# A change to a kernel

A Trainium2 kernel in raw Bass. Each change is traced through the code before it is run; then its result is given, and at the end why.

## The inputs

The reference program's inputs, by name, type and shape:

~~~text
L0_attn_hidden_states: float32 [1, 2048, 512]
L0_attn_w_in: float32 [1284, 512]
L0_attn_conv_w: float32 [768, 4]
L0_attn_conv_b: float32 [768]
L0_attn_A_log: float32 [4]
L0_attn_D: float32 [4]
L0_attn_dt_bias: float32 [4]
L0_attn_w_out: float32 [512, 512]
L0_attn_ln1_w: float32 [512]
L0_attn_ln2_w: float32 [512]
L0_attn_gate_w: float32 [1792, 512]
L0_attn_up_w: float32 [1792, 512]
L0_attn_down_w: float32 [512, 1792]
L0_ffn_qweight: int32 [512, 512]
L0_ffn_scales: float32 [512, 8]
L0_ffn_zeros: float32 [512, 8]
L0_ffn_lora_A: float32 [16, 512]
L0_ffn_lora_B: float32 [512, 16]
L0_ffn_bias: float32 [512]
~~~

## The kernel

This version passes the check below. Parts that the changes do not touch are left out, as marked.

~~~python
import itertools
from contextlib import ExitStack
import concourse.bass as bass
from concourse import mybir
ALU = mybir.AluOpType
ACT = mybir.ActivationFunctionType
F32 = mybir.dt.float32
F16 = mybir.dt.float16
BF16 = mybir.dt.bfloat16
I32 = mybir.dt.int32
AX_X = mybir.AxisListType.X
P = 128
# ... lines 13 to 23 left out
def build(nc, x_in, w_in_t, conv_w, conv_b, a_log, d_skip, dt_bias, w_out_t, ln1_w, ln2_w,
          gate_t, up_t, down_t, q_t, scales_t, zeros_t, lora_a, lora_b_t, bias, out):
    T, DM = x_in.shape
    KB = DM // P
# ... lines 28 to 34 left out
    INTER = gate_t.shape[1]
# ... lines 36 to 38 left out
    CH = ST // P
    NCH = T // P
    PAIR = 2 * P
    NP = INTER // PAIR
    NC = 4
# ... lines 44 to 46 left out
    with ctx:
        def sb(name, shape, dt=F32):
            return ctx.enter_context(nc.sbuf_tensor(name, shape, dt))
        def sem(name):
            return ctx.enter_context(nc.semaphore(name))
        w_ffn = [sb(f"w_ffn{p}", [P, KB, DM], F16) for p in range(2)]
        w_in = [sb(f"w_in{p}", [P, KB, NPROJ], F16) for p in range(2)]
        w_out = sb("w_out", [P, H, DM])
        raw_gu = sb("raw_gu", [P, 2, KB, PAIR])
        raw_d = sb("raw_d", [P, 2, DM])
        xs = sb("xs", [P, NCH, DM])
# ... lines 58 to 72 left out
        x_t = sb("x_t", [P, CH, DM])
        x_half = x_t[:, :, :].rearrange("p j n -> p (j n)").bitcast(F16)
        w_gu = [x_half[:, 2048 * p:2048 * (p + 1)].rearrange("p (g k n) -> p g k n", g=2, k=KB) for p in range(2)]
        n0 = sb("n0", [P, DM])
        hn = sb("hn", [P, DM])
        h2n = sb("h2n", [P, DM])
        n1 = sb("n1", [P, DM])
        n0_p, hn_p, h2n_p = (sb(name, [P, 2, DM], F16) for name in ("n0_p", "hn_p", "h2n_p"))
        x2 = sb("x2", [P, 2, DM])
        junk = sb("junk", [P, DM], BF16)
# ... lines 83 to 87 left out
        S = sb("S", [P, 2, H, P])
# ... lines 89 to 119 left out
        q_raw = early.bitcast(I32)[:, 0:KB, DM:2 * DM]
        wf = early[:, KB:2 * KB, DM:2 * DM]
# ... lines 122 to 127 left out
        zt, sc, w_rows, sel_rows = (early[:, n, 0:DM] for n in range(4))
        nT32 = [n_T[:, 2 * s * KB * P:2 * (s + 1) * KB * P].bitcast(F32).rearrange("p (k t) -> p k t", k=KB) for s in range(2)]
        cT_all = raw_gu[:, :, :, :].rearrange("p g k n -> p (g k n)").bitcast(F16)
        cT = [cT_all[:, 1024 * s:1024 * (s + 1)].rearrange("p (a k t) -> p a k t", a=2, k=KB) for s in range(NC)]
        o_t = [x_t[:, s, :] for s in range(NC)]
# ... lines 133 to 141 left out
        hb = sb("hb", [P, DM])
# ... lines 143 to 158 left out
        d_f = sb("d_f", [P, 1])
# ... lines 160 to 187 left out
        a_all = sb("a_all", [P, NT])
        ncs = sb("ncs", [P, 2, NT])
        sp = sb("sp", [P, 6, NT])
        wv = sb("wv", [P, 2, H])
        PS = ctx.enter_context(nc.psum_tensor("PS", [P, 8, 512], F32))
        B_P = (0, 1, 2)
        B_TA, B_TB, B_G, B_CS, B_YT, B_SS = range(2, 8)
        W_IN_PIECES = (slice(DI, DI + 2 * P), slice(DI + 2 * P, NPROJ), slice(0, DI))
        W_BANKS = ((4, 5), (6, 7))
        B_MAX = 6
        MAX_AT = (0, 2 * P)
        SLOTS = ((0, 1, 2), (3, 4), (5, 6, 7), (8, 9))
        NPL = CB + ZB
# ... lines 201 to 206 stand in the diff
            return (h2n if c < CH and c % 2 else hn)[:, :]
        def hn_parts(c):
            return ((hn_p, n0_p, h2n_p, hn_p)[c] if c < CH else hn_p)[:, :, :]
        def bank(b):
            return PS[:, b, :]
        def heads(b):
            return PS[:, b, :].rearrange("p (h q) -> p h q", h=H)
        def chunk_of(t, c):
            return t[:, bass.ds(c, 1), :].rearrange("p o n -> p (o n)")
        def tokens_of(t, c):
            return t[:, :, :, bass.ds(c * P, P)]
        s_x = [sem(f"s_x{j}") for j in range(CH)]
        s_q = [sem(f"s_q{k}") for k in range(KB)]; s_la = sem("s_la"); s_small = sem("s_small"); s_hb = sem("s_hb"); s_head = sem("s_head")
        s_win = [sem(f"s_win{k}") for k in range(KB)]; s_wout = sem("s_wout"); s_raw = sem("s_raw")
        s_o = [sem(f"s_o{k}") for k in range(NC)]
# ... lines 222 to 224 left out
        s_cT = [sem(f"s_cT{k}") for k in range(NC)]
# ... lines 226 to 249 left out
        e_gated_lo, e_down, e_acc, e_w_gu0, e_w_gu1d, e_w_hi, e_fold, e_mk = (
            sem(n) for n in "e_gated_lo e_down e_acc e_w_gu0 e_w_gu1d e_w_hi e_fold e_mk".split())
        e_scx, e_wscale, e_dsx, e_descale, e_c_var, e_c_rstd, e_c_scale = (
            sem(n) for n in "e_scx e_wscale e_dsx e_descale e_c_var e_c_rstd e_c_scale".split())
        e_cn_hi, e_cn_lo, e_cffn, e_c_bias, e_out, e_c_bn = (
            sem(n) for n in "e_cn_hi e_cn_lo e_cffn e_c_bias e_out e_c_bn".split())
        W_HI_G = [4 * p - 1 for p in range(NP)]
# ... lines 257 to 288 left out
        NU = (NP - 1) * 4
        UNITS = [(p, x, u) for p in range(1, NP)
# ... lines 291 to 294 left out
        DOWNS = [(0, c) for c in range(2 * CH, NCH)] + [(p, c) for p in range(1, NP - 1) for c in range(NCH)]
# ... lines 296 to 334 left out
        def p_bank(m, idx):
            return bank((7 * m + idx) % N_P)
# ... lines 337 to 340 left out
        def _(sp_):
            def load_x(c, j):
                sp_.dma_start(x_t[:, j, :], x_in[bass.ds(c * P, P), :]).then_inc(s_x[j], 16)
            q_v = q_t.rearrange("(k p) n -> p k n", p=P)
            w_in_v = w_in_t.rearrange("(k p) n -> p k n", p=P)
            def load_q(k):
                sp_.dma_start(q_raw[:, k, :], q_v[:, k, :]).then_inc(s_q[k], 16)
            load_x(0, 0)
            load_q(0)
            sp_.wait_ge(e_wzero, 1)
            sp_.dma_start(sc[0:NG, :], scales_t).then_inc(s_la, 16)
            sp_.wait_ge(e_wzero, 2)
            sp_.dma_start(w_rows[R_LORA:R_LORA + RANK, :], lora_b_t).then_inc(s_la, 16)
            load_q(1)
            load_x(1, 1)
            sp_.dma_start(hb[:, :], bias.broadcast_to([P, DM])).then_inc(s_hb, 16)
# ... lines 357 to 360 left out
            for k in range(KB):
                sp_.dma_start(raw_in[:, k, :], w_in_v[:, k, :]).then_inc(s_win[k], 16)
            sp_.dma_start(w_out[:, :, :], w_out_t.rearrange("(h p) n -> p h n", p=P)).then_inc(s_wout, 16)
            sp_.dma_start(cb[:, :], conv_b).then_inc(s_small, 16)
            sp_.dma_start(dsk[:, :], d_skip.broadcast_to([P, H])).then_inc(s_small, 16)
            sp_.dma_start(dtb[:, :], dt_bias.broadcast_to([P, H])).then_inc(s_small, 16)
            sp_.dma_start(ln2[:, :], ln2_w).then_inc(s_small, 16)
            gate_v = gate_t.rearrange("(k p) f -> p k f", p=P)
            up_v = up_t.rearrange("(k p) f -> p k f", p=P)
            def load_pair(p):
                cols = bass.ds(p * PAIR, PAIR)
                if p > 1:
                    sp_.wait_ge(e_w_gu1d, p * 2 - 1)
                sp_.dma_start(raw_gu[:, 0, :, :], gate_v[:, :, cols]).then_inc(s_raw, 16)
                sp_.dma_start(raw_gu[:, 1, :, :], up_v[:, :, cols]).then_inc(s_raw, 16)
                if p > 1:
                    sp_.wait_ge(e_w_gu1d, p * 2)
                sp_.dma_start(raw_d[:, :, :], down_t[cols, :].rearrange("(b p) n -> p b n", p=P)).then_inc(s_raw, 16)
            def across(dst, src, done):
                out_ = dst.rearrange("p a k t -> p (a k) t")
                sp_.dma_start_transpose(out_, src.rearrange("p a n -> p (a n)")).then_inc(done, 16)
            def t0(c):
                sp_.wait_ge(e_n0_lo, c - NF + 1)
                sp_.wait_ge(e_ffn, c - 1)
                across(nT[c % 2], n0_p[:, :, :], s_n0T)
            def t1(c):
                sp_.wait_ge(e_hn_lo, c + 1)
                across(tokens_of(h2, c), hn_parts(c), s_h1[c] if c < CH else s_hT)
            def t2(c):
                sp_.wait_ge(e_h2_lo, c + 1)
                sp_.wait_ge(e_proj, (c // CH + 1) * NPL)
                across(tokens_of(h2, c), h2n_p[:, :, :], s_h2T)
            def next_x(c):
                if c + CH < NCH:
                    sp_.wait_ge(e_x1, c + 1)
# ... lines 396 to 409 left out
            sp_.wait_ge(e_cv, NPC)
            load_pair(0)
            for c in range(NCH):
# ... lines 413 to 415 left out
                if c == 3 * CH + 1:
                    sp_.wait_ge(e_w_gu1d, 2)
# ... lines 418 to 421 left out
                    t1(a)
                    next_x(a)
            t2(NCH - 1)
            for p in range(2, NP):
                load_pair(p)
            def c_t(c):
                sp_.wait_ge(e_cn_lo, c + 1)
                if c >= NC:
                    sp_.wait_ge(e_cffn, c - NC + 1)
                across(cT[c % NC], c_np[c % NC], s_cT[c % NC])
            for c in range(NC):
                c_t(c)
            for c in range(NCH):
# ... lines 435 to 443 stand in the diff
            def chain(ins):
                n_self[0] += 1
                ins.then_inc(e_pool, 1)
                po.wait_ge(e_pool, n_self[0])
            def rsqrt(dst, src):
                return po.tensor_tensor(dst, src, mhalf[:, 0:src.shape[-1]], ALU.pow)
            def shift(dst, r, mean):
                return po.tensor_scalar(dst, r, mean, -1.0, ALU.mult, ALU.mult)
            def ln0(c, j):
                po.wait_ge(e_x_var, c + 1)
                rsqrt(r0[:, c:c + 1], mv0[:, c, 2:3]).then_inc(e_x_rstd, 1)
                po.wait_ge(e_x_rstd, c + 1)
                shift(b0[:, c:c + 1], r0[:, c:c + 1], mv0[:, c, 0:1]).then_inc(e_x_scale, 1)
            def xb(c, j):
# ... lines 458 to 460 left out
                po.dma_start(x_t[:, j, :], hb[:, :], accum_op=ALU.add).then_inc(s_xb[c % 2], 16)
# ... lines 462 to 466 left out
            def scan_c(c, j):
                cols = slice(j * P, (j + 1) * P)
                s = (c // CH) % 2
                po.wait_ge(e_ecs, c + 1)
                po.wait_ge(e_G, c + 1)
                po.tensor_tensor(xbc[s][:, 2:CB, cols], xbc[s][:, 2:CB, cols], ecs[:, j % 2, :, :], ALU.mult).then_inc(e_Cdec, 1)
            def scan_d(c, j):
# ... lines 474 to 476 left out
                po.tensor_tensor(S[:, j % 2, :, :], S[:, j % 2, :, :], d_diag[:, :, :], ALU.add).then_inc(e_SD, 1)
            def rms2(c, j):
                po.wait_ge(e_ssq, c + 1)
                po.tensor_scalar(ms[:, c:c + 1], ssq[:, c:c + 1], DOWN / DM, EPS * DOWN, ALU.mult, ALU.add).then_inc(e_ms, 1)
# ... lines 481 to 483 left out
                po.dma_start(chunk_of(xs, c), x2[:, j % 2, :], accum_op=ALU.add).then_inc(s_acc[c % 2], 16)
# ... lines 485 to 529 left out
            ln1_chain(5, 1)
            ln0(6, 2)
            xb(6, 2)
            ln0(7, 3)
            xb(7, 3)
            ln1_chain(6, 2)
            ln0(8, 0)
            xb(8, 0)
            ln1_chain(7, 3)
            ln0(9, 1)
            scan_c(0, 0)
            scan_d(0, 0)
            def step(c):
                a = c + 2 * CH
# ... lines 544 to 550 stand in the diff
                if a + 2 < NCH:
                    ln0(a + 2, (a + 2) % CH)
                early_sums = c in (3 * CH, 3 * CH + 1)
# ... lines 554 to 566 stand in the diff
                    po.wait_ge(e_tlo, 4 * (q - 1) + r_ + 1)
            def t_op(q, n):
                t1, t3, t2_, t4 = (t_sum(q, r_) for r_ in range(4))
                def whole(dst, low, odd):
                    chain(po.tensor_tensor(dst, t_part(q, 0, low, odd), t_part(q, 1, low, odd), ALU.add))
                if n == 0:
                    po.wait_ge(s_h2T, T_SEEN[q] * 16)
                    if q == 0:
                        po.wait_ge(e_hn_lo, NCH)
                        po.wait_ge(s_n0T, (NCH - NF) * 16)
                        po.wait_ge(s_hT, (NCH - CH) * 16)
                    t_ready(q, T1)
                    whole(t1, 0, 0)
                elif n == 1:
# ... lines 581 to 599 left out
            def s_adds(p):
# ... lines 601 to 606 left out
                po.tensor_tensor(s_tmp[0], a21, a22, ALU.add).then_inc(e_sadd, 1)
# ... lines 608 to 612 left out
            def x_add(d):
# ... lines 614 to 618 left out
                else:
                    po.wait_ge(e_acc, c + 1)
                po.wait_ge(e_ev, d + 1)
                po.dma_start(chunk_of(xs, c), d_tmps[d % 3], accum_op=ALU.add).then_inc(s_acc[d % 3], 16)
# ... lines 623 to 629 left out
            def unit(m):
                p, n = UNITS[m][0], m % 4
                ds = downs_of(m)
                for d in ds:
                    x_add(d)
                if p + 1 < NP and n == 2:
# ... lines 636 to 641 left out
            def c_bias(c):
                po.wait_ge(e_cn_hi, c + 1)
                po.tensor_tensor(chunk_of(xs, c), chunk_of(xs, c), hb[:, :], ALU.add).then_inc(e_c_bias, 1)
# ... lines 645 to 655 left out
            for c in range(NCH):
                c_bias(c)
                if c + NC < NCH:
                    c_norm(c + NC, c % NC)
        @block.scalar
        def _(ac):
# ... lines 662 to 672 left out
            def tc0(c):
# ... lines 674 to 676 left out
                ac.activation(nT32[c % 2].rearrange("p k t -> p (k t)"), bank(B_TA), ACT.Copy).then_inc(e_n0T, 1)
            def hi1(c, j):
# ... lines 679 to 687 left out
                for dst in (hn_of(c), hn_parts(c)[:, 0, :]):
                    last = ac.activation(dst, chunk_of(xs, c), ACT.Identity, scale=r1[:, c, 1:2], bias=b1[:, c, 1:2])
# ... lines 690 to 695 left out
            def renorm(c):
                if c > 0:
                    ac.wait_ge(e_x2, c)
                ac.activation(n1[:, :], chunk_of(xs, c), ACT.Identity, scale=r1[:, c, 0:1], bias=b1[:, c, 0:1]).then_inc(e_n1, 1)
# ... lines 700 to 702 left out
            def scan1(c, j):
# ... lines 704 to 707 left out
                ac.activation(tm[:, s, :, :], PS[:, B_TB, 0:2 * P].rearrange("p (a t) -> p a t", a=2), ACT.Copy).then_inc(e_xB_T, 1)
# ... lines 709 to 748 left out
            def conv_pre(b):
# ... lines 750 to 753 left out
                ac.activation(pre[:, w, NTAP - 1:], bank(PLAN["proj", 0, b][0]), ACT.Copy).then_inc(e_conv, 1)
                ac.wait_ge(e_conv, b + 1)
                ac.activation(hist[:, b, :], pre[:, w, ST:], ACT.Copy).then_inc(e_hist, 1)
            def conv_post(b):
                ac.wait_ge(*taps_done(b))
                ac.activation(xbc[0][:, b, :], bank(B_CONV[b]), ACT.Identity, scale=d_ih[:, :], bias=cb[:, b:b + 1])
                if b > 0:
                    ac.wait_ge(e_xbc, b)
                ac.activation(th[:, 0, :], bank(B_CONV[b]), ACT.Tanh, scale=d_ih[:, :], bias=cb[:, b:b + 1]).then_inc(e_tanh, 1)
            def conv(i, b):
                w = b % 2
                src = bank(PLAN["proj", i, b][0])
# ... lines 766 to 780 left out
            def tanh_z(i, h):
# ... lines 782 to 784 left out
                ac.activation(th[:, 1, :], bank(PLAN["proj", i, CB + h][0]), ACT.Tanh, scale=d_ih[:, :]).then_inc(e_tanh_z, 1)
# ... lines 786 to 858 left out
            def prologue():
                conv_pre(0)
                hi1(4, 0)
                for k in range(KB):
                    ac.activation(w_ffn[0][:, k, :], wf[:, k, :], ACT.Copy, scale=sw[:, 0:1]).then_inc(e_fhi, 1)
# ... lines 864 to 942 left out
            def hi_st(p, x, part):
                cols = slice(x * P, (x + 1) * P)
                g, u, s_ = w_st[x]
                if part == 0:
                    ac.wait_ge(e_norm, p)
                    first = ac.activation(g[:, 0, :, :], raw_gu[:, 0, :, cols], ACT.Copy)
                    if x == 0:
                        first.then_inc(e_w_hi, 1)
                    return ac.activation(u[:, 0, :, :], raw_gu[:, 1, 2:4, cols], ACT.Copy)
                if part == 1:
                    ac.wait_ge(e_sadd, p * 4)
                    ac.activation(s_[:, 0, 0, :, :], s_tmp[0][:, :, cols], ACT.Copy)
                    return ac.activation(s_[:, 0, 1, :, :], s_tmp[1][:, :, cols], ACT.Copy)
                return ac.activation(s_[:, 0, 2:4, :, :], s34[:, :, :, cols], ACT.Copy)
# ... lines 957 to 1014 left out
            def evict(d):
                p = DOWNS[d][0]
                ac.wait_ge(e_dn, d + 1)
                if d >= 3:
                    ac.wait_ge(*added(d - 3))
                else:
                    ac.wait_ge(*x2_added(NCH - 2))
                    ac.wait_ge(*x2_added(NCH - 1))
                ac.activation(d_tmps[d % 3], bank(d_bank(d)), ACT.Copy, scale=d_d[:, p % 3:p % 3 + 1]).then_inc(e_ev, 1)
            def gate_a(p, n):
# ... lines 1025 to 1029 left out
                ac.activation(gt[:, n % 2, :], bank(gu_bank(p, n, 0)), ACT.Tanh, scale=dgh[:, 0:1]).then_inc(e_tanh_g, 1)
# ... lines 1031 to 1049 left out
            gate_a(0, EARLY_GU + 3)
            for part in range(3):
                st_b(1, part)
            gate_b(0, EARLY_GU + 3)
            def weight_work(p, n, part):
                if n == 0 and p > 1:
                    st_b(p, part)
                elif p + 1 < NP:
                    if n == 2:
                        norm(p + 1, part)
                    if n == 3 and (part > 0 or p > 1):
                        st_a(p + 1, part)
            def unit(m):
                p, n = UNITS[m][0], m % 4
# ... lines 1064 to 1075 stand in the diff
                if m == 0:
                    ac.wait_ge(e_gated_lo, 2 * NS)
                    dn_hi(1)
                if n != 2:
                    weight_work(p, n, 0)
                if len(ds) > 1:
                    evict(ds[1])
                weight_work(p, n, 0 if n == 2 else 1)
                if len(ds) > 2:
                    evict(ds[2])
                weight_work(p, n, 1 if n == 2 else 2)
                if m == NU - 1:
                    c_hi(0, 0)
                if len(ds) > 2:
                    evict(ds[3])
# ... lines 1091 to 1097 left out
            def c_hi(c, k):
                if c == NC - 1:
                    ac.wait_ge(*added(max(d for d in range(N_D) if d % 3 == 2)))
                ac.wait_ge(e_c_scale, c + 1)
                if c >= NC:
                    ac.wait_ge(s_cT[k], (c // NC) * 16)
                for dst in (c_n[k], c_np[k][:, 0, :]):
                    last = ac.activation(dst, chunk_of(xs, c), ACT.Identity, scale=rC[:, c:c + 1], bias=bC[:, c:c + 1])
# ... lines 1106 to 1109 left out
            c_hi(NC - 1, NC - 1)
            hi_s(NU - 1, 1)
            for c in range(NC, NCH):
                c_hi(c, c % NC)
        @block.vector
        def _(ve):
# ... lines 1116 to 1136 left out
            def stats(src, mv, stat, e_link, base, e_ve):
                link(ve.bn_stats(stat, src), e_link, base + 1)
                link(ve.bn_aggr(mv[:, 0:2], stat), e_link, base + 2)
                if mv.shape[-1] > 3:
                    ve.tensor_scalar(mv[:, 2:3], mv[:, 1:2], EPS, None, ALU.add)
                    ve.tensor_scalar(mv[:, 3:4], mv[:, 1:2], (1.0 + EPS) * DOWN, EPS * EPS * DOWN, ALU.mult, ALU.add).then_inc(e_ve, 1)
                else:
                    ve.tensor_scalar(mv[:, 2:3], mv[:, 1:2], EPS, DOWN, ALU.add, ALU.mult).then_inc(e_ve, 1)
# ... lines 1145 to 1151 left out
            def ffn_weight(k):
# ... lines 1153 to 1155 left out
                chain(ve.scalar_tensor_tensor(wf[:, k, :], bank(s_), LORA_SCALE, q_raw[:, k, :], ALU.mult, ALU.mult))
                ve.scalar_tensor_tensor(wf[:, k, :], bank(z), LORA_SCALE, wf[:, k, :], ALU.mult, ALU.add).then_inc(e_wf, 1)
# ... lines 1158 to 1162 left out
            def max_row(n):
                ve.wait_ge(e_maxT, n + 1)
                ve.tensor_reduce(mx1[:, n:n + 1], PS[0:1, B_MAX, MAX_AT[n]:MAX_AT[n] + P], AX_X, ALU.max).then_inc(e_max1, 1)
            def ffn_lo():
                for k in range(KB):
                    ve.wait_ge(e_fhi, k + 1)
                    ve.scalar_tensor_tensor(w_ffn[1][:, k, :], wf[:, k, :], sw[:, 0:1], w_ffn[0][:, k, :],
# ... lines 1170 to 1175 left out
            def both_scales():
                ve.wait_ge(e_all, 2)
                chain(ve.tensor_copy(mxa[:, :], PS[:, B_MAX, :].rearrange("p (n q) -> p n q", q=MAX_AT[1])[:, :, P]))
# ... lines 1179 to 1181 left out
            def small_scales():
                chain(ve.tensor_scalar(d_f[:, :], pw[:, 0:1], 0.5 * 2.0 ** -W_TOP / ACT_SCALE, None, ALU.mult))
# ... lines 1184 to 1193 left out
            def w_in_lo(n):
                ve.wait_ge(e_whi, n + 1)
                piece = W_IN_PIECES[n]
                for k in range(KB):
                    last = ve.scalar_tensor_tensor(w_in[1][:, k, piece], raw_in[:, k, piece], lsw[:, k:k + 1], w_in[0][:, k, piece],
# ... lines 1199 to 1206 left out
            def lo0(c, j):
                ve.wait_ge(e_n0_hi, c + 1)
                lo(n0_p, n0[:, :]).then_inc(e_n0_lo, 1)
# ... lines 1210 to 1216 left out
            def x1_stats(c, j, b):
                ve.wait_ge(e_ffn, c + 1)
                ve.wait_ge(*biased(c))
                link(ve.scalar_tensor_tensor(chunk_of(xs, c), bank(b), 0.5 / ACT_SCALE if c < NF else d_f[:, :], x_t[:, j, :], ALU.mult, ALU.add),
                     e_x1, c + 1)
                stats(chunk_of(xs, c), mv1[:, c, :], st6[:, 1, :], e_x1_bn, c * 2, e_x1_var)
            def cut_decay(i, k):
                base = i * 3
                rows = PS[:, B_TB, ROW_AT:ROW_AT + P]
                if k == 0:
                    ve.wait_ge(e_cs_col, i + 1)
                    ve.tensor_copy(cs_b[0:K_CS, :], rows[0:K_CS]).then_inc(e_cs_cut, 1)
                    ve.tensor_scalar(ncs[:, i % 2, :], PS[:, B_TB, COL_AT:COL_AT + NT], -1.0, None, ALU.mult).then_inc(e_ncs, 1)
# ... lines 1230 to 1242 left out
            def scan1(c, j):
# ... lines 1244 to 1248 left out
                for h in range(H):
                    last = ve.scalar_tensor_tensor(S[:, s, h, :], heads(B_G)[:, h, :], dt[:, (c // CH) % 2, j * H + h:j * H + h + 1], Ld[:, h, :],
                                                   ALU.mult, ALU.mult)
                last.then_inc(e_S, 1)
            def gate_y(c, j):
                cols = slice(j * P, (j + 1) * P)
# ... lines 1255 to 1257 left out
                y = szs[(c // CH) % 2][:, :, cols]
                ve.scalar_tensor_tensor(y, heads(B_YT), d_ih[:, :], y, ALU.mult, ALU.mult).then_inc(e_y, 1)
            def advance(c, j):
# ... lines 1261 to 1263 left out
                for h in range(H):
                    last = ve.scalar_tensor_tensor(state[:, h, :], state[:, h, :], ecs[:, s, h, P - 1:P], heads(B_SS)[:, h, :],
                                                   ALU.mult, ALU.add)
                last.then_inc(e_state, 1)
            def residual2(c, j):
# ... lines 1269 to 1272 left out
                ve.tensor_tensor(x2[:, j % 2, :], n1[:, :], bank(PLAN["w", c][0]), ALU.add).then_inc(e_x2, 1)
            def taps(i, b, beside=None):
# ... lines 1275 to 1277 left out
                for k in range(NTAP - 1):
                    if k > 0:
                        ve.wait_ge(e_tapx, base + k)
                    ins = ve.scalar_tensor_tensor(xbc[i % 2][:, b, :], pre[:, w, k:k + ST], cw[:, b, k:k + 1], xbc[i % 2][:, b, :],
                                                  ALU.mult, ALU.add)
# ... lines 1283 to 1285 left out
            def silu(i, b):
                ve.wait_ge(e_tanh, i * CB + (b + 1))
                ve.scalar_tensor_tensor(xbc[i % 2][:, b, :], th[:, 0, :], 1.0, xbc[i % 2][:, b, :], ALU.add, ALU.mult).then_inc(e_xbc, 1)
            def silu_z(i, h):
                ve.wait_ge(e_tanh_z, i * ZB + (h + 1))
                ve.scalar_tensor_tensor(szs[i % 2][:, h, :], th[:, 1, :], 1.0, bank(PLAN["proj", i, CB + h][0]), ALU.add, ALU.mult).then_inc(e_sz, 1)
# ... lines 1292 to 1309 left out
            def bound_row(p):
                ve.wait_ge(e_maxT, 2 + p + 1)
                chain(ve.tensor_reduce(mr[:, :], PS[0:3, mx_bank(p), 0:P], AX_X, ALU.max))
# ... lines 1313 to 1315 left out
            def scale_read(p):
                ve.wait_ge(e_all, 2 + p + 1)
                scale_link(p, itertools.count(1))(ve.tensor_copy(mxa3[:, :], PS[:, mx_bank(p), P:P + 3]))
# ... lines 1319 to 1324 left out
            def lo_gu(x):
                cols = slice(x * P, (x + 1) * P)
                for g in range(2):
                    last = ve.scalar_tensor_tensor(w_gu[1][:, g, :, cols], raw_gu[:, g, :, cols], sw3[:, g:g + 1], w_gu[0][:, g, :, cols],
# ... lines 1329 to 1341 left out
            def lo_g(x):
                cols = slice(x * P, (x + 1) * P)
                g = w_st[x][0]
                return ve.tensor_tensor(g[:, 1, :, :], raw_gu[:, 0, :, cols], g[:, 0, :, :], ALU.subtract)
            def lo_sums(x):
                cols = slice(x * P, (x + 1) * P)
                g, u, s_ = w_st[x]
                for n in range(2):
                    ve.tensor_tensor(s_[:, 1, n, :, :], s_tmp[n][:, :, cols], s_[:, 0, n, :, :], ALU.subtract)
                ve.tensor_tensor(s_[:, 1, 2:4, :, :], s34[:, :, :, cols], s_[:, 0, 2:4, :, :], ALU.subtract)
                return ve.tensor_tensor(u[:, 1, :, :], raw_gu[:, 1, 2:4, cols], u[:, 0, :, :], ALU.subtract)
# ... lines 1353 to 1365 left out
            def t_los(q, *rows):
                for r_ in rows:
                    t_lo(q, r_)
            def softplus(i, k):
# ... lines 1370 to 1375 left out
                if k == 0:
                    ve.wait_ge(e_dt_mm, i + 1)
                    both = PS[:, B_TB, DT_AT:DT_AT + 2 * NT].rearrange("p (c a h) -> p c a h", c=CH, a=2)
                    ve.scalar_tensor_tensor(four(v), both[:, :, 1, :], d_i[:, :], rep(dtb), ALU.mult, ALU.add).then_inc(e_spx, 1)
                    ve.wait_ge(e_spx, base + 1)
                    ve.scalar_tensor_tensor(four(v), both[:, :, 0, :], d_i[:, :], four(v), ALU.mult, ALU.add).then_inc(e_spx, 1)
# ... lines 1382 to 1387 left out
                elif k == 3:
                    ve.wait_ge(e_sp_exp, i + 1)
                    ve.tensor_scalar(s1, u, 2.0, None, ALU.add).then_inc(e_spx, 1)
# ... lines 1391 to 1402 left out
                elif k < 14:
                    ve.wait_ge(e_spx, base + k)
                    ve.scalar_tensor_tensor(q, q, 1.0 / (13 - 2 * (k - 8)), s2, ALU.add, ALU.mult).then_inc(e_spx, 1)
                elif k == 14:
                    ve.wait_ge(e_spx, base + 14)
                    ve.scalar_tensor_tensor(q, q, 1.0, s1, ALU.add, ALU.mult).then_inc(e_spx, 1)
                elif k == 15:
                    ve.tensor_scalar(v, v, 0.0, None, ALU.max).then_inc(e_spx, 1)
                elif k == 16:
                    ve.wait_ge(e_spx, base + 16)
                    ve.scalar_tensor_tensor(dt[:, i % 2, :], q, 2.0, v, ALU.mult, ALU.add).then_inc(e_spx, 1)
# ... lines 1414 to 1425 left out
            def prologue():
                lo1(4, 0)
                ffn_lo()
                prep0(7, 3)
                softplus(0, 0)
                softplus(0, 1)
                softplus(0, 2)
                lo0(6, 2)
                for k in range(3, 18):
                    softplus(0, k)
                silu(0, 0)
                w_in_lo(2)
                lo1(5, 1)
# ... lines 1439 to 1447 stand in the diff
                lo1(6, 2)
                prep0(8, 0)
                taps(0, 5)
                x1_stats(7, 3, PLAN["f", 7][0])
                silu(0, 4)
                lo0(8, 0)
                silu_z(0, 0)
                silu(0, 5)
                silu_z(0, 1)
                prep0(9, 1)
                weights(0, 0)
                silu_z(0, 2)
                scan1(0, 0)
                lo1(7, 3)
                silu_z(0, 3)
            def step(c):
# ... lines 1464 to 1489 left out
                if a + 1 < NCH:
                    lo0(a + 1, (a + 1) % CH)
# ... lines 1492 to 1503 left out
                if c == 3 * CH:
                    t_los(0, 0, 1, 2, 3)
# ... lines 1506 to 1549 left out
                if c == 3 * CH + 2:
                    t_los(1, 0, 1, 2, 3)
# ... lines 1552 to 1589 left out
            def gate_up(p, n):
# ... lines 1591 to 1595 left out
                link(ve.scalar_tensor_tensor(gt[:, w, :], gt[:, w, :], 1.0, bank(gu_bank(p, n, 0)), ALU.add, ALU.mult), e_silu_g, s + 1)
                ve.scalar_tensor_tensor(gp[:, w, :], gt[:, w, :], GATED_SCALE, bank(gu_bank(p, n, 1)), ALU.mult, ALU.mult).then_inc(e_gated, 1)
# ... lines 1598 to 1606 left out
            def down(i):
                for t in range(CH):
                    c = i * CH + t
                    ve.wait_ge(e_down, c + 1)
                    ve.scalar_tensor_tensor(xs[:, c, :], bank(4 + t), d_d[:, 0:1], xs[:, c, :], ALU.mult, ALU.add).then_inc(e_acc, 1)
            def finish_a(m):
# ... lines 1613 to 1615 left out
                ve.wait_ge(e_tanh_g, 2 * NS + 2 * m + 2)
                ve.scalar_tensor_tensor(th_s[1], th_s[1], 1.0, u4, ALU.add, ALU.mult).then_inc(e_silu_g, 1)
            def finish_b(m):
                k = m % 2
                ve.wait_ge(e_silu_g, 2 * NS + 2 * m + 2)
                ve.scalar_tensor_tensor(c22[k], th_s[1], GATED_SCALE, c22[k], ALU.mult, ALU.mult).then_inc(e_gated, 1)
            def lo_s(m, ab):
                p, x, u = UNITS[m]
                hi, lo_ = (m_of(p, x)[:, a, 2 * u + ab, :] for a in range(2))
                ve.wait_ge(e_gated_hi, 2 * NS + 2 * m + ab + 1)
                ve.tensor_tensor(lo_, (c22 if ab else u3)[m % 2], hi, ALU.subtract).then_inc(e_gated_lo, 1)
            def unit(m):
                p, n, k = UNITS[m][0], m % 4, m % 2
                base = 7 * m
# ... lines 1630 to 1645 stand in the diff
                    descale(p + 1)
                ve.wait_ge(e_tanh_g, 2 * NS + 2 * m + 1)
                ve.scalar_tensor_tensor(th_s[0], th_s[0], 1.0, c11, ALU.add, ALU.mult).then_inc(e_silu_g, 1)
                if m == NU - 1:
                    tail(0)
                ve.wait_ge(e_gu, 2 * NS + base + 4)
                ve.wait_ge(e_add, base + 2)
                ve.tensor_tensor(u3[k], u2, p_bank(m, IP7), ALU.add).then_inc(e_add, 1)
                if n == 0:
                    st_b(p)
                    dn_lo(p)
                if p + 1 < NP:
                    if n == 1:
                        bound_g(p + 1, 0)
                        bound_g(p + 1, 1)
                        bounds(p + 1)
                if m == NU - 1:
                    tail(1)
                ve.wait_ge(e_gu, 2 * NS + base + 5)
                ve.tensor_tensor(u4, u2, p_bank(m, IP5), ALU.add).then_inc(e_add, 1)
                ve.wait_ge(e_add, base + 3)
                ve.tensor_tensor(c22[k], u3[k], p_bank(m, IP5), ALU.add).then_inc(e_add, 1)
                if p + 1 < NP and n == 3:
                    if m > 3:
# ... lines 1670 to 1677 stand in the diff
                if m == NU - 1:
                    tail(2)
                    c_lo(0, 0)
                ve.wait_ge(e_gu, 2 * NS + base + 6)
                ve.wait_ge(e_add, base + 4)
                ve.tensor_tensor(u4, u4, p_bank(m, IP3), ALU.add).then_inc(e_add, 1)
                if m == NU - 1:
                    tail(3)
                    c_lo(1, 1)
                ve.wait_ge(e_gu, 2 * NS + base + 7)
                ve.tensor_tensor(u3[k], u3[k], p_bank(m, IP4), ALU.subtract).then_inc(e_add, 1)
                if p + 1 < NP and n == 1 and m > 1:
                    bound_row(p + 1)
            def tail(t):
                ve.wait_ge(e_down, 2 * CH + t + 1)
                ve.wait_ge(*added(DOWNS.index((NP - 2, t))))
                link(ve.scalar_tensor_tensor(chunk_of(xs, t), bank(tail_bank(t)), d_d[:, (NP - 1) % 3:(NP - 1) % 3 + 1], chunk_of(xs, t), ALU.mult, ALU.add),
                     e_acc, 2 * CH + t + 1)
                c_stats(t, t)
            def c_stats(c, k):
                stats(chunk_of(xs, c), mvC[:, c, :], st6[:, k % 2, :], e_c_bn, c * 2, e_c_var)
            def c_lo(c, k):
                ve.wait_ge(e_cn_hi, c + 1)
                lo(c_np[k], c_n[k]).then_inc(e_cn_lo, 1)
            def c_out(c, k):
                ve.wait_ge(e_cffn, c + 1)
# ... lines 1704 to 1710 stand in the diff
            descale(1)
            gate_lo(0, EARLY_GU)
            gate_up(0, EARLY_GU + 1)
            gate_lo(0, EARLY_GU + 1)
            down(0)
            st_g(1)
            st_a(1)
            gate_up(0, EARLY_GU + 2)
            gate_lo(0, EARLY_GU + 2)
            t_los(2, 0, 1)
            down(1)
            t_los(2, 2, 3)
            gate_up(0, EARLY_GU + 3)
# ... lines 1724 to 1728 left out
            lo_s(NU - 1, 0)
            lo_s(NU - 1, 1)
# ... lines 1731 to 1735 left out
            for c in range(NCH):
                while done < min(c + NC + 1, NCH):
                    c_lo(done, done % NC)
                    done += 1
                c_out(c, c % NC)
# ... lines 1741 to 1743 left out
        def _(pe):
            def product(out_, lhs, rhs, n_k, first=True, last=True):
                todo = [(k, a, b) for k in range(n_k) for a, b in PARTS]
                for n, (k, a, b) in enumerate(todo):
                    ins = pe.matmul(out_, lhs(a, b, k), rhs(a, b, k), start=first and n == 0, stop=last and n == len(todo) - 1)
                return ins
            def ffn_parts(k):
                s_, z = W_BANKS[k % 2]
                cols = slice(k * P, (k + 1) * P)
                if k >= 2:
                    pe.wait_ge(e_wf, k - 1)
                pe.matmul(bank(s_), sel_rows[:, cols], sc[:, :], start=True, stop=True)
                if k == 0:
                    pe.wait_ge(e_zs, 1)
                pe.matmul(bank(z), sel_rows[:, cols], w_rows[:, :], start=True, stop=True).then_inc(e_parts, 1)
            def f(c):
# ... lines 1760 to 1764 left out
                product(bank(b), lambda a, b, k: nT[c % 2][:, a, k, :], lambda a, b, k: w_ffn[b][:, k, :], KB).then_inc(e_ffn, 1)
            def proj(i, q):
                b, freed = PLAN["proj", i, q]
                at = DI + q * P if q < CB else (q - CB) * P
                tokens = slice(i * ST, (i + 1) * ST)
# ... lines 1770 to 1779 left out
                product(bank(b), lambda a, b, k: w_in[b][:, k, at:at + P], lambda a, b, k: h2T[a][:, k, tokens], KB).then_inc(e_proj, 1)
            def steps(i):
# ... lines 1782 to 1785 left out
                for j in range(CH):
                    at, tokens = DT_AT + j * 2 * H, slice((i * CH + j) * P, (i * CH + j + 1) * P)
                    for k in range(KB):
                        pe.matmul(PS[:, B_TB, at:at + 2 * H], h2T[0][:, k, tokens], w_dt[:, k, :], start=k == 0, stop=False)
                    for k in range(KB):
                        last = pe.matmul(PS[:, B_TB, at:at + H], h2T[1][:, k, tokens], w_dt[:, k, 0:H], start=False, stop=k == KB - 1)
                last.then_inc(e_dt_mm, 1)
            def csm(i):
# ... lines 1794 to 1796 left out
                pe.matmul(PS[:, B_TB, COL_AT:COL_AT + NT], tri[:, :], dA[:, 0, 0:NT], start=True, stop=True)
                pe.matmul(PS[0:K_CS, B_TB, ROW_AT:ROW_AT + P], dA[:, :, :].rearrange("p r n -> p (r n)")[:, 0:K_CS], tri[:, :],
                          start=True, stop=True).then_inc(e_cs_col, 1)
            def s1(c):
                i, j = divmod(c, CH)
                cols = slice(j * P, (j + 1) * P)
# ... lines 1803 to 1813 left out
                for n in range(2):
                    last = pe.transpose(PS[:, B_TB, n * P:(n + 1) * P], xbc[i % 2][:, n, cols], ident[:, :])
# ... lines 1816 to 1822 left out
            def s1_bc(c):
                i, j = divmod(c, CH)
                cols = slice(j * P, (j + 1) * P)
# ... lines 1826 to 1829 left out
                pe.matmul(heads(B_G), xbc[i % 2][:, 1, cols], xbc[i % 2][:, 2:CB, cols], start=True, stop=True).then_inc(e_G, 1)
# ... lines 1831 to 1837 left out
            def s2_state(c, j):
                s = j % 2
                cols = slice(j * P, (j + 1) * P)
# ... lines 1841 to 1843 left out
                for h in range(H):
                    last = pe.matmul(heads(B_YT)[:, h, :], state[:, h, :], xbc[(c // CH) % 2][:, 2 + h, cols], start=False, stop=h == H - 1)
# ... lines 1846 to 1852 left out
            def w(c):
# ... lines 1854 to 1859 left out
                for h in range(H):
                    last = pe.matmul(bank(b), y[:, h, (c % CH) * P:(c % CH + 1) * P], w_out[:, h, :], start=h == 0, stop=h == H - 1)
                last.then_inc(e_wo, 1)
            def conv_taps(b):
# ... lines 1864 to 1866 left out
                for k in range(NTAP):
                    last = pe.matmul(bank(B_CONV[b]), dw[:, b, k, :], pre[:, b % 2, k:k + ST], start=k == 0, stop=k == NTAP - 1)
# ... lines 1869 to 1889 left out
            def bound_turn(p):
                pe.wait_ge(e_max, 2 + p + 1)
                if p < 2:
                    pe.wait_ge(*PLAN["mx", p][1])
                elif p == 2:
                    pe.wait_ge(e_acc, 2 * CH)
                else:
                    pe.wait_ge(e_wscale, p)
                b = PLAN["mx", p][0] if p < 2 else B_MX
                pe.transpose(PS[0:3, b, 0:P], mx3[:, :], ident[:, :]).then_inc(e_maxT, 1)
            def bound_spread(p):
                b = PLAN["mx", p][0] if p < 2 else B_MX
                pe.wait_ge(e_max1, 2 + p + 1)
                pe.matmul(PS[:, b, P:P + 3], ones3[:, :], mdg[:, :], start=True, stop=True).then_inc(e_all, 1)
            def step(c):
                i, j = divmod(c, CH)
# ... lines 1906 to 1918 stand in the diff
                    proj(i + 1, SLOTS[j][0])
                    if j == 0:
                        steps(i + 1)
                    if j == 2 and c < 2 * CH:
                        csm(i + 1)
                else:
                    gate_up(0, j)
                if c == 2 * CH + 2:
                    bound_spread(0)
                w(c)
                if c == 2 * CH + 2:
                    csm(i + 1)
                if c == NCH - 1:
                    bound_turn(1)
# ... lines 1933 to 1935 left out
            def keep_warm(n):
                for _ in range(n):
                    pe.matmul(bank(B_SS), junk[:, 0:P], junk[:, :], start=True, stop=True)
            def first_t0(c):
# ... lines 1940 to 1942 left out
                for k in range(KB):
                    last = pe.transpose(PS[:, B_TA, k * P:(k + 1) * P], n0[:, k * P:(k + 1) * P], ident[:, :])
                last.then_inc(e_n0_tr, 1)
            def first_f(c):
# ... lines 1947 to 1949 left out
                for k in range(KB):
                    if c == 0:
                        pe.wait_ge(e_wf, k + 1)
                    last = pe.matmul(bank(B_P[c % 2]), nT32[c % 2][:, k, :], wf[:, k, :], start=k == 0, stop=k == KB - 1)
                last.then_inc(e_ffn, 1)
            def max_turn(n):
                pe.wait_ge(e_max, n + 1)
                pe.transpose(PS[0:1, B_MAX, MAX_AT[n]:MAX_AT[n] + P], mx[:, n:n + 1], ident[:, :]).then_inc(e_maxT, 1)
            def max_spread(n):
                pe.wait_ge(e_max1, n + 1)
                pe.matmul(PS[:, B_MAX, MAX_AT[n] + P:MAX_AT[n] + P + 1], tri[0:1, :], mx1[0:1, n:n + 1], start=True, stop=True).then_inc(e_all, 1)
# ... lines 1961 to 1989 left out
            def gate_up(p, n):
# ... lines 1991 to 2007 left out
                for g in range(2):
                    last = product(bank(gu_bank(p, n, g)), lambda a, b, kb: w_gu[b][:, g, kb, x * P:(x + 1) * P],
                                   lambda a, b, kb: h2T[a][:, kb, i * ST:(i + 1) * ST], KB)
# ... lines 2011 to 2013 left out
            def gated_product(b, p, c):
                i, t = divmod(c, CH)
                cols = slice(t * P, (t + 1) * P)
                pe.wait_ge(e_w_gu1d, p * 2 + 2)
                pe.wait_ge(*tile_lo(p, i))
                return product(bank(b), lambda a, b_, kb: m_of(p, kb)[:, a, i, cols], lambda a, b_, kb: w_dn[p % 2][:, b_, kb, :], 2)
            def down(i):
                for t in range(CH):
                    n = i * CH + t
                    if n - (CH - 1) > 0:
                        pe.wait_ge(e_acc, n - (CH - 1))
# ... lines 2025 to 2034 left out
            def down_in_unit(d):
                if d < 2:
                    pe.wait_ge(e_acc, 2 * CH)
# ... lines 2038 to 2040 left out
            def seventh(m, idx):
# ... lines 2042 to 2051 left out
                else:
                    pe.wait_ge(e_acc, 2 * CH)
# ... lines 2054 to 2062 left out
                product(p_bank(m, idx), lambda a, b, k: lhs(a, k), lambda a, b, k: rhs(b, k), 2).then_inc(e_gu, 1)
            def unit(m):
# ... lines 2065 to 2069 left out
                ds = downs_of(m)
                seventh(m, IP1)
                if p + 1 < NP and m % 4 == 2:
                    bound_spread(p + 1)
                seventh(m, IP2)
                down_in_unit(ds[0])
# ... lines 2076 to 2080 left out
                if len(ds) > 2:
                    down_in_unit(ds[1])
                if m == NU - 1:
                    down_tail(0)
                seventh(m, IP7)
                if len(ds) > 1:
                    down_in_unit(ds[len(ds) // 2])
                if m == NU - 1:
                    down_tail(1)
                seventh(m, IP5)
                if len(ds) > 2:
                    down_in_unit(ds[3])
                if m == NU - 1:
                    down_tail(2)
# ... lines 2095 to 2103 stand in the diff
                elif t < CH:
                    pe.wait_ge(e_acc, 2 * CH + t)
                elif t < CH + 2:
                    pe.wait_ge(e_ev, N_D)
                elif t == CH + 2:
                    pe.wait_ge(e_acc, 2 * CH + CH)
                elif t == CH + 3:
                    pe.wait_ge(e_add, 7 * NU)
                else:
                    pe.wait_ge(e_acc, 2 * CH + t - 3)
                gated_product(tail_bank(t), NP - 1, t).then_inc(e_down, 1)
            def c_f(c, k):
# ... lines 2116 to 2122 stand in the diff
                down_tail(t)
            for c in range(NCH):
                c_f(c, c % NC)
                if N_LEAD + c < NCH:
                    down_tail(N_LEAD + c)
def kernel(L0_attn_hidden_states, L0_attn_w_in, L0_attn_conv_w, L0_attn_conv_b, L0_attn_A_log, L0_attn_D,
           L0_attn_dt_bias, L0_attn_w_out, L0_attn_ln1_w, L0_attn_ln2_w, L0_attn_gate_w, L0_attn_up_w,
           L0_attn_down_w, L0_ffn_qweight, L0_ffn_scales, L0_ffn_zeros, L0_ffn_lora_A, L0_ffn_lora_B, L0_ffn_bias):
    import numpy as np
    import concourse.bacc as bacc
    from concourse.bass_utils import run_bass_kernel_spmd
    x = np.asarray(L0_attn_hidden_states)
    def columns(v):
        return np.asarray(v).reshape(-1, P).T
# ... lines 2137 to 2164 left out
~~~

## The check

Each version is built for the chip and then run in the instruction-level simulator with its race detector on. The run must end, and the outputs must be finite and agree with the reference within bounds. A version can fail by a data race, a semaphore race, a deadlock, NaN or inf, wrong values, a read of memory that it has not written, or a refusal by the build. The simulator fills memory that was never written with NaN and refuses most reads of bytes that still belong to an earlier tile. The race detector takes semaphore waits and drains, with what follows from them, as order. Queue order serves between TensorE's matmuls and transposes, except in the row-tile case below; on another engine it does not order a compute instruction's write after an earlier compute instruction's read, whatever the distance. It also counts as data races, when nothing orders them, two engines on one PSUM bank and 32-partition quadrant, reads included; two matmuls from different row tiles of one tiling mode into one bank and quadrant; and two Pool instructions in which different Q7 cores both read or both write the same 16 partitions, the cores being counted from each operand's start partition. A wait on an engine's compute instruction covers its earlier compute instructions. Most reads of SBUF or PSUM bytes last written under another tensor's name are refused, padding included.

## Change 1, to the kernel above

~~~diff
--- before.py
+++ after.py
@@ -201,6 +201,7 @@
         DT_AT, COL_AT, ROW_AT = 2 * P, 2 * P + 32, 3 * P
         ORDERS = ((0, 1, 2, 4, 5, 6, 3, 7), tuple(range(2 * NS)))
         EARLY_GU = 4
+        HALF_COLS = (slice(0, DM // 2), slice(DM // 2, DM))
         def order_of(p):
             return ORDERS[min(p, 1)]
         def hn_of(c):
@@ -435,9 +436,14 @@
                 if c + NC < NCH:
                     c_t(c + NC)
                 sp_.wait_ge(e_out, c + 1)
-                sp_.dma_start(out[bass.ds(c * P, P), :], o_t[c % NC]).then_inc(s_o[c % NC], 16)
+                if c < NCH - 1:
+                    sp_.dma_start(out[bass.ds(c * P, P), :], o_t[c % NC]).then_inc(s_o[c % NC], 16)
+                else:
+                    for n, cols in enumerate(HALF_COLS):
+                        sp_.wait_ge(e_out, c + n + 1)
+                        sp_.dma_start(out[bass.ds(c * P, P), cols], o_t[c % NC][:, cols]).then_inc(s_o[c % NC], 16)
             for k in range(NC):
-                sp_.wait_ge(s_o[k], 16 * (NCH // NC))
+                sp_.wait_ge(s_o[k], 16 * (NCH // NC + (k == (NCH - 1) % NC)))
         @block.gpsimd
         def _(po):
             n_self = [0]
@@ -544,7 +550,8 @@
                 if a < NCH:
                     ln1_chain(a, a % CH)
                 if c + 1 < NCH:
-                    scan_c(c + 1, (c + 1) % CH)
+                    if c != 2 * CH + 3:
+                        scan_c(c + 1, (c + 1) % CH)
                     scan_d(c + 1, (c + 1) % CH)
                 if a + 1 < NCH:
                     xb(a + 1, (a + 1) % CH)
@@ -554,13 +561,15 @@
                 if early_sums:
                     sums(c)
                 rms2(c, c % CH)
+                if c == 2 * CH + 2:
+                    scan_c(c + 2, (c + 2) % CH)
                 if not early_sums:
                     sums(c)
             def sums(c):
                 for n in T_EARLY.get(c, ()):
                     t_op(n // N_TOP, n % N_TOP)
             N_TOP = 8
-            T_EARLY = {2 * CH + 2: range(0, 4), 2 * CH + 3: range(4, 8), 3 * CH: range(8, 12),
+            T_EARLY = {2 * CH + 2: range(0, 3), 2 * CH + 3: range(3, 8), 3 * CH: range(8, 12),
                        3 * CH + 1: range(12, 16), 3 * CH + 2: range(16, 20)}
             def t_ready(q, r_):
                 if q > 0:
@@ -1064,12 +1073,15 @@
                 ds = downs_of(m)
                 if m > 0:
                     hi_s(m - 1, 0)
+                if m == 4:
+                    evict(ds[0])
                 copy_p1(m)
                 if m > 0:
                     hi_s(m - 1, 1)
                 if m == 3:
                     st_a(p + 1, 0)
-                evict(ds[0])
+                if m != 4:
+                    evict(ds[0])
                 tanh_s(m, 0)
                 if m == 1:
                     t_his(3, 0, 1, 2, 3)
@@ -1439,9 +1451,9 @@
                 silu(0, 1)
                 for k in range(4):
                     cut_decay(0, k)
+                lo0(7, 3)
                 taps(0, 3)
                 x1_stats(6, 2, PLAN["f", 6][0])
-                lo0(7, 3)
                 silu(0, 2)
                 taps(0, 4)
                 silu(0, 3)
@@ -1630,16 +1642,19 @@
                 if m > 0:
                     finish_a(m - 1)
                     finish_b(m - 1)
+                if m > 0 and m != 3:
                     lo_s(m - 1, 0)
                 ve.wait_ge(e_p1, m + 1)
                 ve.wait_ge(e_gu, 2 * NS + base + 2)
                 ve.tensor_tensor(c11, p1s, p_bank(m, IP2), ALU.add).then_inc(e_add, 1)
-                if m > 0:
+                if m > 0 and m != 3:
                     lo_s(m - 1, 1)
                 ve.wait_ge(e_gu, 2 * NS + base + 3)
                 ve.tensor_tensor(u2, p1s, p_bank(m, IP6), ALU.add).then_inc(e_add, 1)
                 if m == 3:
+                    lo_s(m - 1, 0)
                     st_g(p + 1)
+                    lo_s(m - 1, 1)
                 if p + 1 < NP and n == 2 and m > 2:
                     scale_read(p + 1)
                     scales(p + 1)
@@ -1670,8 +1685,9 @@
                         st_g(p + 1)
                     st_a(p + 1)
                 if m == 1:
+                    t_los(3, 0)
                     bound_row(2)
-                    t_los(3, 0, 1, 2, 3)
+                    t_los(3, 1, 2, 3)
                     scale_read(2)
                     scales(2)
                     descale(2)
@@ -1704,7 +1720,12 @@
                 ve.wait_ge(e_c_bias, c + 1)
                 if c >= NC:
                     ve.wait_ge(s_o[k], (c // NC) * 16)
-                ve.scalar_tensor_tensor(o_t[k], bank(k), d_f[:, :], chunk_of(xs, c), ALU.mult, ALU.add).then_inc(e_out, 1)
+                if c < NCH - 1:
+                    ve.scalar_tensor_tensor(o_t[k], bank(k), d_f[:, :], chunk_of(xs, c), ALU.mult, ALU.add).then_inc(e_out, 1)
+                else:
+                    for n, cols in enumerate(HALF_COLS):
+                        ve.wait_ge(e_cffn, c + n + 1)
+                        ve.scalar_tensor_tensor(o_t[k][:, cols], PS[:, k, cols], d_f[:, :], xs[:, c, cols], ALU.mult, ALU.add).then_inc(e_out, 1)
             gate_up(0, EARLY_GU)
             scale_read(1)
             scales(1)
@@ -1906,13 +1927,13 @@
                 a = c + 2 * CH
                 if c + 1 < NCH:
                     s1(c + 1)
-                if c == 2 * CH + 2:
-                    bound_turn(0)
                 if a < NCH:
                     f(a)
                 s2_diag(c, j)
                 s2_state(c, j)
                 s2_inner(c, j)
+                if c == 2 * CH + 2:
+                    bound_turn(0)
                 if c + 1 < NCH:
                     s1_bc(c + 1)
                 if i + 1 < NS:
@@ -2095,9 +2116,11 @@
                 seventh(m, IP3)
                 if m == NU - 1:
                     down_tail(3)
-                if p + 1 < NP and m % 4 == 1:
+                if p + 1 < NP and m % 4 == 1 and m > 1:
                     bound_turn(p + 1)
                 seventh(m, IP4)
+                if m == 1:
+                    bound_turn(2)
             def down_tail(t):
                 if t == 0:
                     pe.wait_ge(e_wscale, NP)
@@ -2116,7 +2139,11 @@
                 pe.wait_ge(s_cT[k], (c // NC + 1) * 16)
                 if c >= NC:
                     pe.wait_ge(e_out, c - NC + 1)
-                product(bank(k), lambda a, b, kb: cT[k][:, a, kb, :], lambda a, b, kb: w_ffn[b][:, kb, :], KB).then_inc(e_cffn, 1)
+                if c < NCH - 1:
+                    product(bank(k), lambda a, b, kb: cT[k][:, a, kb, :], lambda a, b, kb: w_ffn[b][:, kb, :], KB).then_inc(e_cffn, 1)
+                else:
+                    for cols in HALF_COLS:
+                        product(PS[:, k, cols], lambda a, b, kb: cT[k][:, a, kb, :], lambda a, b, kb: w_ffn[b][:, kb, cols], KB).then_inc(e_cffn, 1)
             for m in range(NU):
                 unit(m)
             for t in range(CH, N_LEAD):
~~~

### Trace

1. The hunks in order.
 - `HALF_COLS`: two column slices of DM.
 - SP: the last chunk's store becomes two DMAs, each waiting on `e_out` and incrementing `s_o[3]`; the final wait for that slot grows by 16.
 - Pool `step`: `scan_c(12)` moves from step 11 to step 10, after `rms2`. It touches `xbc`, `ecs`, `e_Cdec`.
 - `T_EARLY`: early sum op 3 moves from step 10 to step 11.
 - ScalarE `unit`: at m == 4, `evict(ds[0])` goes ahead of `copy_p1`.
 - VectorE prologue: `lo0(7, 3)` goes ahead of `taps(0, 3)`.
 - VectorE `unit`: at m == 3 both `lo_s(2, …)` calls move after the `u2` add. They touch `e_gated_lo`.
 - VectorE, m == 1: `t_los(3, 0)` goes before `bound_row(2)`.
 - VectorE `c_out`: the last chunk is done in two halves, each waiting on `e_cffn` and incrementing `e_out`. It reads PSUM bank k.
 - PE `step`: `bound_turn(0)` moves after `s2_inner`.
 - PE `unit`: `bound_turn(2)` moves behind `seventh(1, IP4)`.
 - PE `c_f`: the last chunk becomes two products into `PS[:, k, cols]`, each incrementing `e_cffn`.

2. Sizes. `cT` has 1024 F16 elements split as a=2, k=KB, t=128, so KB = 4 and DM = 512. `ORDERS[0]` lists 8 units as `2 * NS`, so NS = 4. The `w_gu` view fits CH = 4: `x_t` is [P, 4, 512] F32, which is 4096 F16 elements, or two halves of 2048. NCH is then 16, the last chunk is c = 15, and k = 15 % 4 = 3. `HALF_COLS` is 0:256 and 256:512.

3. SP stores: does the count on `s_o[3]` agree? Chunks 3, 7 and 11 give 48 and the two halves give 32, for a total of 80. The final wait is `16 * (NCH // NC + 1)` = 80. For c = 15 the reuse wait in `c_out` asks for 48, which only the three earlier stores can supply, because the two new ones follow `e_out`. The last wait needs the full total, so both DMAs that share the semaphore have landed. This closes.

4. `e_out`: chunks 0 to 14 give 15, and the halves take it to 16 and 17. SP waits c+1 = 16, then for n = 0 waits 16 and for n = 1 waits 17. The first store reads columns 0:256 of `o_t[3]` while VectorE writes 256:512. Those are disjoint SBUF bytes, and SBUF has no bank rule of the PSUM kind. This closes.

5. Pool `scan_c(12)` at step 10 waits `e_ecs >= 13` and `e_G >= 13`. `e_G` 13 is the `s1_bc(12)` matmul in PE step 11. Can PE reach it while Pool is held there? PE step 11 needs `s2_state(11)`, fed by `scan_c(11)` and `scan_d(11)`, which Pool issued earlier in step 10, and `rms2(10)` is also ahead. `e_Cdec` still rises in the order 11, 12. What remains behind the wait is `sums(10)` and step 11. The unseen waits of `s1` and of the `ecs` writer could matter, but no printed line makes them need those.

6. `T_EARLY`: the ranges 0:3 and 3:8 still cover ops 0 to 7 once, in order. VectorE's `t_los(0, …)` comes at c = 12, after the step in which op 3 now runs. No count changes.

7. ScalarE at m == 4: `evict(ds[0])` waits `e_dn`, which PE gives after `seventh(m, IP1)` and `seventh(m, IP2)`. Could IP2 need this unit's `copy_p1`? Its bank is `(7 * m + idx) % N_P`, different from IP1's for any N_P above 1. The waits inside `seventh` are left out, so this stays open but shows no fault.

8. VectorE at m == 3: `lo_s(2, …)` reads `u3[0]` and `c22[0]`, while unit 3 writes `c11`, `u2` and later `u3[1]`, `c22[1]`. Nothing is overwritten early, and `e_gated_lo` keeps its order. `DOWNS` puts p = 0 first, and in the units of p = 1 no down product needs the p = 1 tile of unit 2. The prologue's `lo0(7, 3)` waits `e_n0_hi >= 8`. The ScalarE order behind that is left out.

9. `bound_turn(2)` after IP4 in unit 1: VectorE reaches `bound_row(2)` after the `c22` add and before the IP3 add. PE must issue IP3 and IP4 first. Could their banks need VectorE adds placed behind `bound_row(2)`? The consumption order is IP1, IP2, IP6, IP7, IP5, and all five have been read before that point, so a bank reused from them is already free. `bound_turn(2)` needs `e_max >= 5` and `e_acc >= 8`. `bound_spread(2)` comes only in unit 2. This is consistent. `bound_turn(0)` in step 10 still precedes `bound_spread(0)`; its bank comes from `PLAN`, which is left out.

10. PE `c_f(15, 3)`. The waits are `s_cT[3]` at 64 and `e_out >= 12`. Then, for each half:
`product(PS[:, k, cols], …, KB).then_inc(e_cffn, 1)`.
Fifteen earlier chunks give `e_cffn` = 15. The first half ends at 16, the second at 17. No wait stands between the two products, so PE continues straight into twelve or so matmuls that write columns 256:512 of bank 3. The exact number depends on `PARTS`, which is left out, but is at least KB = 4.

11. VectorE `c_out(15, 3)` first waits `e_cffn >= 16`, then `e_c_bias >= 16` and `s_o[3] >= 48`. For n = 0 it waits `e_cffn >= c + n + 1` = 16 again, then reads `PS[:, 3, 0:256]`. Is the second product finished by then? Value 16 is the first half's increment, so nothing says it is. A wait on 17 stands only before the n = 1 read.

12. Do the halves lie in different banks? `PS` is [P, 8, 512] F32. A bank is 2 KiB, which is 512 fp32 per partition, so columns 0:256 and 256:512 at index 3 are the two halves of one bank, on all four quadrants. The Trainium skill's PSUM page says that TensorE writing and VectorE reading one bank × quadrant collide even at disjoint columns, and that the guard must be by bank × quadrant, not by address. The check counts the pair as a data race.

13. Could another edge order the pair? PE's second product would have to wait on `e_out` 16, and it has no such wait. VectorE would have to wait on 17 before the first read, and waits only 16. `e_c_bias` and `s_o[3]` come from Pool and from earlier stores, neither of which follows PE's second half. No order exists in either direction.

14. Does the second half's `start` damage the first? It clears the `has_written` bits of the bank, not the data, and the first group is complete. Values would be right without the collision, so wrong values are not the first symptom.

15. Weighing: steps 3, 4, 6, 8 and 9 show no fault, apart from the unprinted orders named there. Steps 5 and 7 rest partly on unprinted waits. Steps 10 to 13 give an unordered PE write and VectorE read of PSUM bank 3, present on every schedule. The forecast is a data race at the last chunk's halves.

Verdict before the run: it fails with a data race (chance of passing: 4 in 100).

### Result

The version failed with a data race.

~~~text
PsumBankConflict: PSUM bank conflict (core 0): DVE READ(PS) and the earlier PE WRITE(PS) both use PSUM bank 3, partitions 0-31, and nothing orders them: the earlier instruction is PE instruction #3181 and engine DVE is only synchronized with PE instructions through #3169.
Prior Instruction I-9757 :  PE Matmult out=[dt.float32@PS_set+1792:[[4096, 128], [1, 256]]] in=[dt.float16@w_ffn0_set+1792:[[2048, 128], [1, 256]], dt.float16@raw_gu_set+3968:[[4096, 128], [1, 128]]] start_tensor_calc=False stop_tensor_calc=True tile_size=(128, 128) tile_position=(0, 0)  update:S[e_cffn]++1
Current Instruction I-5637 : DVE TensorScalarPtr wait:S[e_cffn]>=16 out=[dt.float32@x_t_set+1536:[[2048, 128], [1, 256]]] in=[dt.float32@PS_set+1536:[[4096, 128], [1, 256]], dt.float32@d_f_set:[[1, 128], [1, 1]], dt.float32@xs_set+7680:[[8192, 128], [1, 256]]] op0=AluOpType.mult reverse0=False op1=AluOpType.add reverse1=False apply_transpose=False is_tensor_scalar_addr=False is_scalar_tensor_tensor=True is_tensor_tensor_scan=False negate_second_output=False  update:S[e_out]++1
~~~

## Trying a fix

Steps 10 to 13 found it: PE #3181, at `PS` +1792, is the second half's last matmul; the DVE read waits `e_cffn` 16, which reaches only #3169. Each half needs its own bank; waiting for 17 would undo the split. Bank 7 is free behind `s_cT[3]` 64.

~~~diff
--- before.py
+++ after.py
@@ -1726,5 +1726,5 @@
                     for n, cols in enumerate(HALF_COLS):
                         ve.wait_ge(e_cffn, c + n + 1)
-                        ve.scalar_tensor_tensor(o_t[k][:, cols], PS[:, k, cols], d_f[:, :], xs[:, c, cols], ALU.mult, ALU.add).then_inc(e_out, 1)
+                        ve.scalar_tensor_tensor(o_t[k][:, cols], PS[:, k + NC * n, cols], d_f[:, :], xs[:, c, cols], ALU.mult, ALU.add).then_inc(e_out, 1)
             gate_up(0, EARLY_GU)
             scale_read(1)
@@ -2143,6 +2143,6 @@
                     product(bank(k), lambda a, b, kb: cT[k][:, a, kb, :], lambda a, b, kb: w_ffn[b][:, kb, :], KB).then_inc(e_cffn, 1)
                 else:
-                    for cols in HALF_COLS:
-                        product(PS[:, k, cols], lambda a, b, kb: cT[k][:, a, kb, :], lambda a, b, kb: w_ffn[b][:, kb, cols], KB).then_inc(e_cffn, 1)
+                    for n, cols in enumerate(HALF_COLS):
+                        product(PS[:, k + NC * n, cols], lambda a, b, kb: cT[k][:, a, kb, :], lambda a, b, kb: w_ffn[b][:, kb, cols], KB).then_inc(e_cffn, 1)
             for m in range(NU):
                 unit(m)
~~~

The halves now use banks 3 and 7, so the first read meets no PE write, and 17 guards the second. The new risk is an earlier reader of bank 7. `s_cT[3]` 64 follows `c_lo(15)` and `c_hi(15)`, hence every tail and evict before them on VectorE and ScalarE; `c_out` otherwise reads banks 0 to 3. Counts stay unchanged. A later hidden fault is possible but unlikely. Chance of passing: 93 in 100.

The patched version passed the check.

The run confirms that the patch cures the fault: with the second half in bank 7, the first read may still overlap the second product. It gives up no part of the change. Not run on a chip. "Waiting for 17 would undo the split" goes too far: only that overlap would go; both stores would stay. That bank 7 is free rests partly on left-out lines, among them those that call the tails after `tail(3)`.

## Why change 1 failed

The check's text and the PSUM page decide it: two engines may not use one bank and quadrant unordered, even at disjoint columns. Before the change, one product with one increment filled the bank, so the wait in `c_out` covered all of its writes.

A run on a chip would go wrong if the two overlap: the page gives `PSUM_COLLISION`, status 1004 and mostly wrong data for the reader (not run).

The trace in hindsight. The forecast was right. Steps 10 to 13 decided it, and they hold. Step 10's "twelve or so" is exactly 12, by the instruction numbers in the message.

Step 7's "different from IP1's for any N_P above 1" rests on IP values that are left out, and step 8's claim about down products rests on the unprinted `downs_of`. Step 9 passes over `scale_read(2)`, whose wait `e_all >= 5` is met by `bound_spread(2)` in PE unit 2. The patched version keeps these moves and passes, so the doubts of steps 5, 7, 8 and 9 are settled for the check.

To carry over. When one PSUM result is split into column halves so that VectorE or ScalarE can read the first while TensorE computes the second, check whether both halves lie in one 2 KiB bank. If they do, a semaphore per half orders the data but does not keep the two engines off the bank.
